# A change to a kernel

A Trainium2 kernel in Tile for eight cores. Each change is traced through the code before it is run; then its result is given, and at the end why.

## The inputs

From the reference program:

~~~python
kernel_name = 'mk_cond_resid_d2_seqx_r2_7f5997'
_drawn_inputs = setup_float32
def setup_float32(seed: int=0):
    np.random.seed(seed)
    _w = jnp.asarray
    def _rec_inputs():
        import jax
        import jax.numpy as jnp
        _rk = jax.random.key(0)
        x = -0.000125 + 0.9999 * jax.random.normal(jax.random.fold_in(_rk, 1), (8, 512, 512), jnp.float32)
        _lenS = 512 - jax.random.randint(jax.random.fold_in(_rk, 7), (8,), 0, max(1, 512 // 4) + 1, jnp.int32)
        _lenS2 = 512 - jax.random.randint(jax.random.fold_in(_rk, 8), (8,), 0, max(1, 512 // 4) + 1, jnp.int32)
        cond_1024 = 0.00513981 + 1.0024 * jax.random.normal(jax.random.fold_in(_rk, 11), (8, 512), jnp.float32)
        return (x, cond_1024)
    x, cond_1024 = _rec_inputs()
    def _L0_cond_setup():
        import jax, jax.numpy as jnp
        import numpy as np
        IN_FEATURES = 512
        OUT_FEATURES = 512
        BATCH = 32
        SEQ = 512
        EPS = 1e-08
        key = jax.random.key(0)
        k1, k2, k3 = jax.random.split(key, 3)
        Efou = jax.random.normal(k1, (BATCH, SEQ, IN_FEATURES), dtype=jnp.float32)
        y = jax.random.normal(k2, (BATCH, IN_FEATURES), dtype=jnp.float32)
        weight = jax.random.normal(k3, (IN_FEATURES, OUT_FEATURES), dtype=jnp.float32)
        return {'Efou': Efou, 'y': y, 'weight': weight}
    _L0_cond_all = _L0_cond_setup()
    _L0_cond_in = {k: v for k, v in _L0_cond_all.items() if k in ('weight',)}
    del _L0_cond_all
    def _L1_cond_setup():
        import jax, jax.numpy as jnp
        import numpy as np
        EPS = 1e-08
        key = jax.random.key(0)
        ks = jax.random.split(key, 8)
        B, S, D, H = (8, 1024, 512, 512)
        scale = 1.0 / np.sqrt(D)
        return {'input_seq': jax.random.normal(ks[0], (B, S, D), dtype=jnp.float32), 'initial_hidden': jax.random.normal(ks[1], (B, H), dtype=jnp.float32), 'W_f': jax.random.normal(ks[2], (H, D), dtype=jnp.float32) * scale, 'b_f': jnp.zeros((H,), dtype=jnp.float32), 'W_i': jax.random.normal(ks[3], (H, D), dtype=jnp.float32) * scale, 'b_i': jnp.zeros((H,), dtype=jnp.float32), 'W_h': jax.random.normal(ks[4], (H, D), dtype=jnp.float32) * scale, 'b_h': jnp.zeros((H,), dtype=jnp.float32)}
    _L1_cond_all = _L1_cond_setup()
    _L1_cond_in = {k: v for k, v in _L1_cond_all.items() if k in ('W_f', 'b_f', 'W_i', 'b_i', 'W_h', 'b_h')}
    del _L1_cond_all
    return {'x': x, 'cond_1024': cond_1024, 'L0_cond_weight': _L0_cond_in['weight'], 'L1_cond_W_f': _L1_cond_in['W_f'], 'L1_cond_b_f': _L1_cond_in['b_f'], 'L1_cond_W_i': _L1_cond_in['W_i'], 'L1_cond_b_i': _L1_cond_in['b_i'], 'L1_cond_W_h': _L1_cond_in['W_h'], 'L1_cond_b_h': _L1_cond_in['b_h']}
def setup_float32(seed=0):
    import zlib
    import numpy as np
    out = dict(_drawn_inputs(seed))
    spreads = {'L1_cond_b_f': (0.0, 0.8), 'L1_cond_b_i': (0.0, 0.8), 'L1_cond_b_h': (0.0, 0.8)}
    factors = {'L1_cond_W_f': 6.228, 'L1_cond_W_i': 7.557, 'L1_cond_W_h': 4.47}
    for name, (base, spread) in spreads.items():
        noise = np.random.default_rng([zlib.crc32(name.encode()), seed]).standard_normal(out[name].shape)
        drawn = base * np.exp(spread * noise) if base else spread * noise
        out[name] = jnp.asarray(drawn.astype(out[name].dtype))
    for name, factor in factors.items():
        out[name] = (out[name] * factor).astype(out[name].dtype)
    return out
def setup_inputs():
    return {k: jnp.asarray(v).astype(jnp.bfloat16) for k, v in setup_float32(0).items()}
~~~

## The kernel

This version passes the check below.

~~~python
import math
from concourse import mybir
import concourse.bass as bass
from concourse.libnrt import (
    PhysicalAddress,
    get_dma_mask_from_physical,
    logical_to_physical_core_id,
)
ACT = mybir.ActivationFunctionType
OP = mybir.AluOpType
ET = mybir.EngineType
BF = mybir.dt.bfloat16
F32 = mybir.dt.float32
F16 = mybir.dt.float16
GATES = ("L1_cond_W_f", "L1_cond_W_i", "L1_cond_W_h")
EPS = 1e-8
SHIFT = 101
UNIT = 2.0**-SHIFT
BIG = 1e23 * UNIT
SCALE = 2.0**38
P = 128
S = 512
D = 512
HC = 256
NH = D // HC
CORES = 8
DIE = 4
NT = D // P
INV = (2, 3)
FIRST = range(8)
ORDER = (0, 2, 1, 3)
def input_shard_spec():
    b = ("core_a", "core_b", "hbm")
    gate = (("core_a", "core_b"), "hbm")
    return {"x": (b, None, None), "cond_1024": (b, None), **{w: gate for w in GATES}}
def _target(arm):
    base = arm.logical - arm.logical % CORES
    return [
        logical_to_physical_core_id(base + r, arm.node_id_4, trn_type="TRN2")
        for r in range(CORES)
    ]
def _sem(n, rank):
    return 10 + FIRST.index(n) if n in FIRST and rank >= DIE else 2 + n
def _engines(arm, phys, ranks):
    return sum(bin(get_dma_mask_from_physical(phys[r], phys[0])).count("1") for r in ranks)
def kernel(tc, ins, outs):
    nc = tc.nc
    out = outs[0]
    x, cond, W = ins["x"], ins["cond_1024"], ins["L0_cond_weight"]
    gate_w = [ins[w] for w in GATES]
    gate_b = [ins["L1_cond_b_f"], ins["L1_cond_b_i"], ins["L1_cond_b_h"]]
    V, A, G, T = nc.vector, nc.scalar, nc.gpsimd, nc.tensor
    with (
        tc.sbuf_pool(name="sb", bufs=1) as sb,
        tc.tile_pool(name="ps", bufs=1, space=bass.MemoryType.PSUM) as ps,
    ):
        def t(name, shape, dt=BF):
            return sb.tile(shape, dt, name=name)
        def bank(tag, bufs):
            def make(name, shape=(P, 512), dt=F32):
                return ps.tile(list(shape), dt, name=name, tag=tag, bufs=bufs)
            return make
        atile, gtile = bank("a", 4), bank("g", 4)
        crow = t("crow", [NT, P])
        cbn = t("cbn", [P, 3 * NT])
        gn = t("gn", [P, 3, 2 * P])
        xn = t("xn", [P, 4, D])
        wn = t("wn", [P, 4, D])
        xv = x[0].rearrange("(c p) i -> p c i", p=P)
        wv = W.rearrange("(k p) o -> p k o", p=P)
        nc.sync.dma_start(out=xn[:, 0:2], in_=xv[:, 0:2])
        nc.sync.dma_start(out=crow[:], in_=cond.rearrange("u (k q) -> (u k) q", q=P))
        nc.sync.dma_start(out=xn[:, 2:4], in_=xv[:, 2:4])
        for g in range(2):
            nc.sync.dma_start(out=gn[:, g], in_=gate_w[g][:, :])
        for ks in (slice(0, 1), slice(1, 2), slice(2, 4)):
            nc.sync.dma_start(out=wn[:, ks], in_=wv[:, ks])
        def load_b(eng, g):
            eng.dma_start(out=cbn[:, g * NT : (g + 1) * NT], in_=gate_b[g].rearrange("(k q) -> q k", q=P))
        load_b(nc.sync, 0)
        ident = t("ident", [P, P])
        ones = t("ones", [P, 512])
        epsc = t("epsc", [P, 1], F32)
        h0 = t("h0", [P, NT], F32)
        cb = t("cb", [P, 3 * NT], F32)
        nb = t("nb", [P, 3 * NT], F32)
        ys = t("ys", [P, NT], F32)
        mine = [t(f"mine{g}", [P, 2 * P]) for g in range(3)]
        every = [t(f"every{g}", [P, CORES, 2 * P]) for g in range(3)]
        xT = t("xT", [P, 4, S])
        ws = t("ws", [P, 4, D])
        wsq = t("wsq", [P, 4, D])
        dl = t("dl", [P, NT], F32)
        tot = t("tot", [P, 3], F32)
        dd = t("dd", [P, NT], F32)
        x1T = t("x1T", [P, 4, S])
        x1m = t("x1m", [P, 2, S])
        dh0 = t("dh0", [P, NT, P])
        pieces = [(hh, st) for hh in range(NH) for st in range(4)]
        big = [t(f"big{n}", [P, CORES, HC]) for n in range(len(pieces))]
        res = [t(f"res{n}", [P, HC]) for n in range(len(pieces))]
        rT = t("rT", [P, 4, D])
        tri = [t(f"tri{hh}", [P, P]) for hh in range(NH)]
        low = t("low", [P, P])
        pre = [t(f"pre{hh}", [P, 2, S + 1], F32) for hh in range(NH)]
        ep = [t(f"ep{hh}", [P, 2, S]) for hh in range(NH)]
        H = [
            dict(
                ab=t(f"ab{n}", [P, 2, S], BF if n in INV else F32),
                q=t(f"q{n}", [P, S]),
                u=t(f"u{n}", [P, S]),
                w=t(f"w{n}", [P, S], F32),
                sF=t(f"sF{n}", [P, 2, S], F32),
                lgF=t(f"lgF{n}", [P, 2, S], F32),
                pre=pre[n // 2][:, n % 2],
                ar=t(f"ar{n}", [P, S], F32),
                ic=t(f"ic{n}", [P, S]),
                cc=t(f"cc{n}", [P, S]),
                er=t(f"er{n}", [P, S]),
                ep=ep[n // 2][:, n % 2],
                rn=t(f"rn{n}", [P, S]),
            )
            for n in range(NT)
        ]
        with (
            tc.collective(
                replica_groups=[list(range(CORES))],
                shared_outs=[b[:] for b in every + big],
                sems=2 + len(pieces) + len(FIRST) + 1,
            ) as cc,
            tc.manual_schedule(engines={ET.PE, ET.Activation, ET.DVE, ET.Pool}),
        ):
            A.preload_act_table_set("natural_log_exp_and_others")
            G.memset(ident[:], 0.0)
            G.affine_select(out=ident[:], in_=ident[:], compare_op=OP.not_equal, fill=1.0, base=0, pattern=[[-1, P]], channel_multiplier=1)
            V.memset(ones[:], 1.0)
            V.memset(epsc[:], EPS)
            for n in range(NT):
                V.memset(H[n]["pre"][:, 0:1], 0.0)
            V.memset(low[:], SCALE)
            all_k = [ones, low]
            for hh in range(NH):
                G.affine_select(out=tri[hh][:], in_=all_k[hh][:, 0:P], compare_op=OP.is_ge, fill=0.0, base=0, pattern=[[1, P]], channel_multiplier=-1)
            warm = atile("warm")
            def warmup(n):
                for _ in range(n):
                    T.matmul(warm[:], ones[:, 0:P], ones[:], start=True, stop=True)
            xp = [gtile(f"xp{k}", (P, 512), BF) for k in range(4)]
            def x_half(k, cs):
                for c in cs:
                    T.transpose(xp[k][:, c * P : (c + 1) * P], xn[:, c, k * P : (k + 1) * P], ident[:])
            mp = []
            def g_turn(g, make):
                mp.append(make(f"mp{g}", (P, 2 * P), BF))
                for k in range(2):
                    T.transpose(mp[g][:, k * P : (k + 1) * P], gn[:, g, k * P : (k + 1) * P], ident[:])
            def share(g, eng):
                eng(mine[g][:], mp[g][:])
                cc.remote_dma_broadcast_einops(every[g][:], mine[g][:], remote_sem=cc.sems[g // 2], repeat="R p f -> S p R f")
            def scaled(k):
                V.tensor_scalar(ws[:, k], wn[:, k], ys[:, k : k + 1], None, OP.mult)
            warmup(4)
            ccp = atile("ccp", (P, NT), BF)
            T.transpose(ccp[:], crow[:], ident[0:NT, 0:NT])
            V.tensor_scalar(ys[:], ccp[:], 1.0 / math.sqrt(D), None, OP.mult)
            V.tensor_copy(h0[:], ccp[:])
            for k in range(4):
                x_half(k, (0, 1))
            x_half(0, (2, 3))
            A.copy(xT[:, 0, :], xp[0][:])
            x_half(1, (2, 3))
            scaled(0)
            g_turn(0, atile)
            share(0, A.copy)
            for k in (2, 3):
                x_half(k, (2, 3))
            V.tensor_copy(xT[:, 1, :], xp[1][:])
            A.copy(xT[:, 2, :], xp[2][:])
            scaled(1)
            g_turn(1, atile)
            share(1, V.tensor_copy)
            A.activation(wsq[:, 1], wn[:, 1], ACT.Square, scale=ys[:, 1:2])
            V.tensor_copy(xT[:, 3, :], xp[3][:])
            G.tensor_tensor(wsq[:, 0], ws[:, 0], ws[:, 0], OP.mult)
            nc.gpsimd.dma_start(out=gn[:, 2], in_=gate_w[2][:, :])
            for g in (1, 2):
                load_b(nc.gpsimd, g)
            x1p = [atile(f"x1p{o}") for o in range(4)]
            def mix(k, o):
                T.matmul(x1p[o][:], ws[:, k, o * P : (o + 1) * P], xT[:, k, :], start=(k == 0), stop=(k == 3))
            for o in range(4):
                mix(0, o)
            for o in range(4):
                mix(1, o)
            for k in (2, 3):
                scaled(k)
            A.activation(wsq[:, 2], wn[:, 2], ACT.Square, scale=ys[:, 2:3])
            V.tensor_tensor(wsq[:, 3], ws[:, 3], ws[:, 3], OP.mult)
            mix(2, 0)
            vps = gtile("vps")
            for q in range(4):
                for v in range(4):
                    T.matmul(vps[:, v : v + 1], wsq[:, q, v * P : (v + 1) * P], ones[:, 0:1], start=(q == 0 and v == 0), stop=(q == 3 and v == 3))
            mix(3, 0)
            for o in (1, 2, 3):
                mix(2, o)
                mix(3, o)
            A.activation(dl[:], vps[:, 0:NT], ACT.Ln, bias=epsc[:])
            A.activation(dd[:], dl[:], ACT.Exp, scale=-0.5)
            for o in (1, 3):
                A.activation(x1m[:, o // 2], x1p[o][:], ACT.Identity, scale=dd[:, o : o + 1])
            for o in (0, 2):
                V.scalar_tensor_tensor(x1T[:, o], x1p[o][:], dd[:, o : o + 1], xT[:, o], OP.mult, OP.add)
            V.tensor_tensor(x1T[:, 1], x1m[:, 0], xT[:, 1], OP.add)
            def gate(p, g, n, ks):
                for k in ks:
                    w = every[g][:, 2 * n + k // 2, (k % 2) * P : (k % 2 + 1) * P]
                    T.matmul(p[:], w, x1T[:, k], start=(k == ORDER[0]), stop=(k == ORDER[-1]))
            def bias(g, n):
                return cb[:, g * NT + n : g * NT + n + 1]
            def sigmoid(p, g, n):
                A.activation(H[n]["ab"][:, g], p[:], ACT.Sigmoid, bias=bias(g, n))
            def sums(n):
                h = H[n]
                V.scalar_tensor_tensor(h["sF"][:, 0], h["ab"][:, 0], EPS, h["ab"][:, 1], OP.add, OP.add)
                V.scalar_tensor_tensor(h["sF"][:, 1], h["sF"][:, 0], EPS, h["ab"][:, 0], OP.mult, OP.add)
            def exps(p, g, n):
                A.activation(H[n]["ab"][:, g], p[:], ACT.Exp, scale=-1.0, bias=nb[:, g * NT + n : g * NT + n + 1])
            def invert(n):
                ab = H[n]["ab"][:]
                V.tensor_scalar(ab, ab, BIG, UNIT, OP.min, OP.add)
            def widen(n):
                V.tensor_scalar(H[n]["u"][:], H[n]["ab"][:, 1], EPS / UNIT, 1.0, OP.mult, OP.add)
            def product(n):
                V.tensor_tensor(H[n]["q"][:], H[n]["ab"][:, 0], H[n]["u"][:], OP.mult)
            def scale_b(n):
                G.tensor_scalar(H[n]["w"][:], H[n]["ab"][:, 1], 1.0 / EPS, 0.0, OP.mult, OP.add)
            def sum_b(n):
                H[n]["s"] = gtile(f"s{n}")
                T.matmul(H[n]["s"][:], ident[:], H[n]["ab"][:, 1], start=True, stop=False)
            def sum_q(n):
                T.matmul(H[n]["s"][:], ident[:], H[n]["q"][:], start=False, stop=True)
            def sum_F(n):
                G.tensor_tensor(H[n]["sF"][:, 1], H[n]["q"][:], H[n]["w"][:], OP.add)
            def log_s(n):
                A.activation(H[n]["lgF"][:, 0], H[n]["s"][:], ACT.Ln, scale=SCALE, accum_out=tot[:, 0:1] if n == 3 else None)
            def log_F(n):
                A.activation(H[n]["lgF"][:, 1], H[n]["sF"][:, 1], ACT.Ln, scale=EPS * SCALE, accum_out=tot[:, 1:2] if n == 3 else None)
            def sums_pool(n):
                h = H[n]
                V.scalar_tensor_tensor(h["sF"][:, 0], h["ab"][:, 0], EPS, h["ab"][:, 1], OP.add, OP.add)
                G.tensor_scalar(h["w"][:], h["ab"][:, 1], EPS, EPS, OP.add, OP.mult)
                G.tensor_tensor(h["sF"][:, 1], h["ab"][:, 0], h["w"][:], OP.add)
            def logs(n):
                h = H[n]
                A.activation(h["lgF"][:], h["sF"][:], ACT.Ln)
            def prefix(n, lo=0, hi=S):
                h = H[n]
                first = h["pre"][:, lo : lo + 1] if lo else 0.0
                V.tensor_tensor_scan(h["pre"][:, 1 + lo : 1 + hi], h["lgF"][:, 1, lo:hi], h["lgF"][:, 0, lo:hi], first, OP.add, OP.subtract)
            def cand(n):
                h = H[n]
                cp = atile(f"cp{n}")
                gate(cp, 2, n, ORDER)
                return cp
            def cand_dve(n, cp, lo=0, hi=S):
                h = H[n]
                V.scalar_tensor_tensor(h["ic"][:, lo:hi], cp[:, lo:hi], bias(2, n), h["ab"][:, 0 if n in INV else 1, lo:hi], OP.add, OP.mult)
            def cand_act(n, cp, lo=0, hi=S):
                A.activation(H[n]["cc"][:, lo:hi], cp[:, lo:hi], ACT.Identity, bias=bias(2, n))
            def cand_pool(n, lo=0, hi=S):
                h = H[n]
                G.tensor_tensor(h["ic"][:, lo:hi], h["cc"][:, lo:hi], h["ab"][:, 0, lo:hi], OP.mult)
            def argument(n, eng, lo=0, hi=S):
                h = H[n]
                eng.tensor_tensor(h["ar"][:, lo:hi], h["pre"][:, lo:hi], h["lgF"][:, 0, lo:hi], OP.add)
            def decay(n, lo=0, hi=S):
                h = H[n]
                A.activation(h["er"][:, lo:hi], h["ar"][:, lo:hi], ACT.Exp, scale=-1.0, bias=tot[:, 2:3] if n == 3 else h["pre"][:, S : S + 1])
            def weigh(n, lo=0, hi=S):
                h = H[n]
                V.tensor_tensor(h["rn"][:, lo:hi], h["ic"][:, lo:hi], h["er"][:, lo:hi], OP.mult)
            def carry(hh, lo=0, hi=S):
                A.activation(ep[hh][:, :, lo:hi], pre[hh][:, :, 1 + lo : 1 + hi], ACT.Exp)
            ops = {}
            def base(hh, st):
                op = ops[hh, st] = gtile(f"op{hh}{st}", (P, HC))
                for ht in range(2):
                    T.matmul(op[:, ht * P : (ht + 1) * P], x1T[:, 2 * hh + ht, st * P : (st + 1) * P], ident[:], start=(ht == 0), stop=False)
            def carried(hh, st, stop=False):
                op = ops[hh, st]
                for ht in range(2):
                    n = 2 * hh + ht
                    T.matmul(op[:, ht * P : (ht + 1) * P], H[n]["ep"][:, st * P : (st + 1) * P], dh0[:, n], start=False, stop=(stop and ht == 1))
            def head(hh, st):
                base(hh, st)
                carried(hh, st)
            def tail(hh, st, *ks):
                for k in ks or range(st + 1):
                    T.matmul(ops[hh, st][:], (tri[hh] if k == st else all_k[hh])[:, 0:P], rT[:, k, hh * HC : (hh + 1) * HC], start=False, stop=(k == st))
            def place(n):
                hh, st = pieces[n]
                return out[:, st * P : (st + 1) * P, hh * HC : (hh + 1) * HC].rearrange("b p o -> p b o")
            def send(n):
                for arm in tc.SwitchCoreId([ET.Pool], n=512):
                    if arm.logical % CORES == 0:
                        if n == 1:
                            nc.gpsimd.dma_start(out=place(n)[:, 0], in_=res[n][:])
                        continue
                    phys = _target(arm)
                    to = PhysicalAddress.from_phys(phys[0], node_id=arm.node_id_4)
                    rank = arm.logical % CORES
                    cc.remote_dma(
                        big[n][:, rank],
                        res[n][:],
                        remote_sem=cc.sems[_sem(n, rank)],
                        local_sem=cc.sems[-1],
                        pid=to.pnc,
                        routing_id=to.rid,
                        dma_engine_mask=get_dma_mask_from_physical(int(arm) % 128, phys[0]),
                    )
                    if n == len(pieces) - 1:
                        cc.wait_inc(
                            cc.sems[-1],
                            len(pieces) * _engines(arm, phys, [rank]),
                            acquire_for_writing=[r[:] for r in res],
                            block_collective=True,
                        )
            rt = {}
            def banks(hh, *groups):
                for sts in groups:
                    bank = atile(f"rt{hh}{sts[0]}", (P, len(sts), HC), BF)
                    for j, st in enumerate(sts):
                        rt[hh, st] = bank[:, j]
                    rt[hh, sts] = bank[:]
            def turn(hh, *sts):
                for ht in range(2):
                    for st in sts:
                        T.transpose(rt[hh, st][:, ht * P : (ht + 1) * P], H[2 * hh + ht]["rn"][:, st * P : (st + 1) * P], ident[:])
            def turned(hh, st, evac):
                at = slice(st[0], st[-1] + 1) if isinstance(st, tuple) else st
                evac(rT[:, at, hh * HC : (hh + 1) * HC], rt[hh, st])
            def piece(hh, st, eng):
                n = 4 * hh + st
                eng(res[n][:], ops[hh, st][:])
                send(n)
            def gates(n, fn):
                gp = [gtile(f"gp{n}{g}") for g in range(2)]
                for g in range(2):
                    gate(gp[g], g, n, ORDER)
                    if fn:
                        fn(gp[g], g, n)
                return gp
            gp = [gtile(f"gp0{g}") for g in range(2)]
            cc.wait_inc(cc.sems[0], 32, acquire=[every[g][:] for g in range(2)])
            for g in range(2):
                gate(gp[g], g, 0, ORDER[:1])
            g_turn(2, gtile)
            share(2, V.tensor_copy)
            cc.wait_inc(cc.sems[1], 16, acquire=[every[2][:]])
            V.tensor_tensor(x1T[:, 3], x1m[:, 1], xT[:, 3], OP.add)
            for k in ORDER[1:]:
                for g in range(2):
                    gate(gp[g], g, 0, [k])
            V.tensor_copy(cb[:], cbn[:])
            V.tensor_scalar(nb[:], cbn[:], -1.0, -SHIFT * math.log(2.0), OP.mult, OP.add)
            for n in range(NT):
                V.tensor_scalar(dh0[:, n], ident[:], h0[:, n : n + 1], None, OP.mult)
            A.preload_act_table_set("sigmoid_and_others")
            kept = []
            def keep_warm(n):
                kept.append(gtile(f"keep{len(kept)}"))
                for _ in range(n):
                    T.matmul(kept[-1][:], ones[:, 0:P], ones[:], start=True, stop=True)
            for g in range(2):
                sigmoid(gp[g], g, 0)
            sums(0)
            gates(1, sigmoid)
            sums_pool(1)
            A.preload_act_table_set("natural_log_exp_and_others")
            cps = [cand(n) for n in range(2)]
            for n in range(2):
                cand_dve(n, cps[n])
            gp = {n: gates(n, None) for n in INV}
            logs(0)
            logs(1)
            one, two, three, four, rest = (0, P), (P, 2 * P), (2 * P, 3 * P), (3 * P, S), (2 * P, S)
            copy = V.tensor_copy
            prefix(0)
            argument(0, G, *one)
            argument(0, G, P, S)
            for g in range(2):
                exps(gp[2][g], g, 2)
            decay(0, *one)
            prefix(1)
            argument(1, V, *one)
            exps(gp[3][0], 0, 3)
            argument(1, G, P, S)
            decay(1, *one)
            carry(0, *one)
            invert(2)
            scale_b(2)
            weigh(0, *one)
            widen(2)
            weigh(1, *one)
            product(2)
            exps(gp[3][1], 1, 3)
            sum_b(2)
            banks(0, (0,))
            turn(0, 0)
            head(0, 0)
            turned(0, 0, copy)
            sum_F(2)
            tail(0, 0)
            sum_q(2)
            cps.append(atile("cp2"))
            gate(cps[2], 2, 2, ORDER[:2])
            decay(0, P, S)
            invert(3)
            scale_b(3)
            widen(3)
            sum_b(3)
            decay(1, P, S)
            weigh(0, P, S)
            weigh(1, P, S)
            product(3)
            gate(cps[2], 2, 2, ORDER[2:3])
            banks(0, (1,), (2, 3))
            turn(0, 1)
            base(0, 1)
            piece(0, 0, A.copy)
            sum_F(3)
            carry(0, P, 3 * P)
            sum_q(3)
            turned(0, 1, copy)
            turn(0, 2, 3)
            carried(0, 1)
            tail(0, 1)
            turned(0, (2, 3), copy)
            log_s(2)
            log_F(2)
            piece(0, 1, copy)
            prefix(2)
            log_s(3)
            head(0, 2)
            tail(0, 2)
            gate(cps[2], 2, 2, ORDER[3:])
            cps.append(cand(3))
            base(0, 3)
            tail(0, 3, 0, 1, 2)
            log_F(3)
            argument(2, G, *one)
            piece(0, 2, A.copy)
            carry(0, *four)
            carried(0, 3)
            tail(0, 3, 3)
            G.tensor_tensor(tot[:, 2:3], tot[:, 1:2], tot[:, 0:1], OP.subtract)
            for part in (two, three, four):
                argument(2, G, *part)
            prefix(3, *one)
            argument(3, V, *one)
            for n in (3, 2):
                cand_dve(n, cps[n], *one)
            for n in INV:
                decay(n, *one)
            for n in (3, 2):
                weigh(n, *one)
            piece(0, 3, A.copy)
            carry(1, *one)
            prefix(3, *two)
            argument(3, G, *two)
            banks(1, (0,))
            keep_warm(1)
            turn(1, 0)
            head(1, 0)
            turned(1, 0, copy)
            tail(1, 0)
            cand_act(2, cps[2], P, S)
            cand_pool(2, *two)
            cand_dve(3, cps[3], *two)
            prefix(3, *three)
            argument(3, G, *three)
            for n in INV:
                decay(n, *two)
                weigh(n, *two)
            prefix(3, *four)
            piece(1, 0, A.copy)
            carry(1, *two)
            cand_pool(2, *three)
            cand_pool(2, *four)
            keep_warm(1)
            banks(1, (1,), (2,), (3,))
            turn(1, 1)
            head(1, 1)
            tail(1, 1, 0)
            turned(1, 1, copy)
            cand_dve(3, cps[3], *three)
            tail(1, 1, 1)
            for n in INV:
                decay(n, *three)
            piece(1, 1, A.copy)
            for n in INV:
                weigh(n, *three)
            argument(3, V, *four)
            cand_dve(3, cps[3], *four)
            base(1, 2)
            tail(1, 2, 0, 1)
            turn(1, 2)
            base(1, 3)
            tail(1, 3, 0, 1)
            carry(1, *three)
            turned(1, 2, copy)
            carried(1, 2)
            tail(1, 2, 2)
            tail(1, 3, 2)
            for n in INV:
                decay(n, *four)
                weigh(n, *four)
            piece(1, 2, A.copy)
            carry(1, *four)
            turn(1, 3)
            carried(1, 3)
            turned(1, 3, copy)
            tail(1, 3, 3)
            piece(1, 3, A.copy)
            for arm in tc.SwitchCoreId([ET.Pool, ET.SP], n=512):
                if arm.logical % CORES:
                    continue
                phys = _target(arm)
                for n in range(len(pieces)):
                    view = place(n)
                    if n != 1:
                        nc.sync.dma_start(out=view[:, 0], in_=res[n][:])
                    for ranks in (range(1, DIE), range(DIE, CORES)) if n in FIRST else (range(1, CORES),):
                        lo, hi = ranks[0], ranks[-1] + 1
                        cc.wait_inc(cc.sems[_sem(n, lo)], _engines(arm, phys, ranks), acquire=[big[n][:, lo:hi]])
                        nc.sync.dma_start(out=view[:, lo:hi], in_=big[n][:, lo:hi])
~~~

## The check

Each version is built for the chip and then run in the instruction-level simulator with its race detector on. The run must end, and the outputs must be finite and agree with the reference within bounds. A version can fail by a data race, a semaphore race, a deadlock, NaN or inf, wrong values, a read of memory that it has not written, or a refusal by the build. The simulator fills memory that was never written with NaN and refuses most reads of bytes that still belong to an earlier tile. Tile gives a tile its slot at its first write; tiles of one tag take their slots in the order in which the code first writes them, while other ready work may be reordered; a deadlock over slots is found when the kernel is built. The race detector takes semaphore waits and drains, with what follows from them, as order. Queue order serves between TensorE's matmuls and transposes, except in the row-tile case below; on another engine it does not order a compute instruction's write after an earlier compute instruction's read, whatever the distance. It also counts as data races, when nothing orders them, two engines on one PSUM bank and 32-partition quadrant, reads included; two matmuls from different row tiles of one tiling mode into one bank and quadrant; and two Pool instructions in which different Q7 cores both read or both write the same 16 partitions, the cores being counted from each operand's start partition. A wait on an engine's compute instruction covers its earlier compute instructions. Most reads of SBUF or PSUM bytes last written under another tensor's name are refused, padding included.

## Change 1, to the kernel above

~~~diff
--- before.py
+++ after.py
@@ -91,7 +91,7 @@
         ws = t("ws", [P, 4, D])
         wsq = t("wsq", [P, 4, D])
         dl = t("dl", [P, NT], F32)
-        tot = t("tot", [P, 3], F32)
+        tot = t("tot", [P, 2, 3], F32)
         dd = t("dd", [P, NT], F32)
         x1T = t("x1T", [P, 4, S])
         x1m = t("x1m", [P, 2, S])
@@ -243,9 +243,9 @@
             def sum_F(n):
                 G.tensor_tensor(H[n]["sF"][:, 1], H[n]["q"][:], H[n]["w"][:], OP.add)
             def log_s(n):
-                A.activation(H[n]["lgF"][:, 0], H[n]["s"][:], ACT.Ln, scale=SCALE, accum_out=tot[:, 0:1] if n == 3 else None)
+                A.activation(H[n]["lgF"][:, 0], H[n]["s"][:], ACT.Ln, scale=SCALE, accum_out=tot[:, n - 2, 0:1])
             def log_F(n):
-                A.activation(H[n]["lgF"][:, 1], H[n]["sF"][:, 1], ACT.Ln, scale=EPS * SCALE, accum_out=tot[:, 1:2] if n == 3 else None)
+                A.activation(H[n]["lgF"][:, 1], H[n]["sF"][:, 1], ACT.Ln, scale=EPS * SCALE, accum_out=tot[:, n - 2, 1:2])
             def sums_pool(n):
                 h = H[n]
                 V.scalar_tensor_tensor(h["sF"][:, 0], h["ab"][:, 0], EPS, h["ab"][:, 1], OP.add, OP.add)
@@ -276,10 +276,12 @@
                 eng.tensor_tensor(h["ar"][:, lo:hi], h["pre"][:, lo:hi], h["lgF"][:, 0, lo:hi], OP.add)
             def decay(n, lo=0, hi=S):
                 h = H[n]
-                A.activation(h["er"][:, lo:hi], h["ar"][:, lo:hi], ACT.Exp, scale=-1.0, bias=tot[:, 2:3] if n == 3 else h["pre"][:, S : S + 1])
+                A.activation(h["er"][:, lo:hi], h["ar"][:, lo:hi], ACT.Exp, scale=-1.0, bias=tot[:, n - 2, 2:3] if n in INV else h["pre"][:, S : S + 1])
             def weigh(n, lo=0, hi=S):
                 h = H[n]
                 V.tensor_tensor(h["rn"][:, lo:hi], h["ic"][:, lo:hi], h["er"][:, lo:hi], OP.mult)
+            def total(n):
+                G.tensor_tensor(tot[:, n - 2, 2:3], tot[:, n - 2, 1:2], tot[:, n - 2, 0:1], OP.subtract)
             def carry(hh, lo=0, hi=S):
                 A.activation(ep[hh][:, :, lo:hi], pre[hh][:, :, 1 + lo : 1 + hi], ACT.Exp)
             ops = {}
@@ -431,34 +433,37 @@
             piece(0, 0, A.copy)
             sum_F(3)
             carry(0, P, 3 * P)
-            sum_q(3)
             turned(0, 1, copy)
-            turn(0, 2, 3)
             carried(0, 1)
             tail(0, 1)
-            turned(0, (2, 3), copy)
+            sum_q(3)
+            turn(0, 2, 3)
             log_s(2)
             log_F(2)
             piece(0, 1, copy)
-            prefix(2)
+            turned(0, (2, 3), copy)
             log_s(3)
             head(0, 2)
+            gate(cps[2], 2, 2, ORDER[3:])
             tail(0, 2)
-            gate(cps[2], 2, 2, ORDER[3:])
+            prefix(2, *one)
+            argument(2, G, *one)
+            total(2)
+            prefix(2, *two)
             cps.append(cand(3))
             base(0, 3)
             tail(0, 3, 0, 1, 2)
             log_F(3)
-            argument(2, G, *one)
             piece(0, 2, A.copy)
             carry(0, *four)
             carried(0, 3)
             tail(0, 3, 3)
-            G.tensor_tensor(tot[:, 2:3], tot[:, 1:2], tot[:, 0:1], OP.subtract)
+            total(3)
             for part in (two, three, four):
                 argument(2, G, *part)
             prefix(3, *one)
             argument(3, V, *one)
+            prefix(2, *rest)
             for n in (3, 2):
                 cand_dve(n, cps[n], *one)
             for n in INV:
~~~

### Trace

1. The diff, hunk by hunk.
 - `tot` becomes `[P, 2, 3]` F32, 24 bytes a partition in place of 12.
 - `log_s` and `log_F` always accumulate, into `tot[:, n - 2, 0:1]` and `tot[:, n - 2, 1:2]`.
 - `decay` takes `tot[:, n - 2, 2:3]` as bias for both n of `INV`.
 - `total(n)` is a new Pool subtraction on `tot`.
 - In the schedule `sum_q(3)` and `turn(0, 2, 3)` come after `tail(0, 1)`; `turned(0, (2, 3), copy)` comes after `piece(0, 1, copy)`; `gate(cps[2], ..., ORDER[3:])` comes before `tail(0, 2)`.
 - `prefix(2)` is split into `*one`, `*two` and `*rest`. `argument(2, G, *one)` is moved up, `total(2)` is added, and `prefix(2, *rest)` is placed after `argument(3, V, *one)`. Touched: `pre[1][:, 0]`, `ar2`, tags "a" and "g".

2. `tot` first. Calls with n = 2 give index 0, with n = 3 index 1. Columns 0 and 1 of each row are written by `log_s(n)` and `log_F(n)`, and column 2 by `total(n)`. For n = 2: `log_s(2)`, `log_F(2)`, later `total(2)`, and `decay(2, *one)` after that. For n = 3: `log_s(3)`, `log_F(3)`, `total(3)`, then `decay(3, *one)`. Is `log_s` or `log_F` called for n = 0 or 1, which would give a negative index? No: those heads use `logs(n)`, and `decay(0)`, `decay(1)` take the `pre` column. The operands are `[P, 1]` F32 in SBUF; the Trainium skill's ScalarE page allows a `[128,1]` pointer bias and an accumulator output. Pool touches only SBUF here. Every new `tot` read has an earlier writer under the same name.

3. Is the new bias for head 2 the right value? The scan adds `lgF[:, 1]` and subtracts `lgF[:, 0]`, so `pre[S]` is the sum of column 1 less the sum of column 0. `total(2)` computes `tot[..1] - tot[..0]`, the same quantity up to rounding. It also removes the need to finish the scan before `decay(2, *one)`, which explains why the scan could be deferred.

4. PE and slot order. Does moving `sum_q(3)` break the `s3` group? `sum_b(3)` opens it with `start=True` in its own bank, `sum_q(3)` closes it, and `log_s(3)` follows both. The "g" tiles are first written in the order s2, op00, s3, op01, op02, op03, as before. The last readers of op00 and s2, `piece(0, 0)` and `log_s(2)`, both stand before `head(0, 2)`, so two slots come free for op02 and op03. The "a" order cp2, rt01, rt02, cp3 is unchanged, and cp3 follows the release of rt00 through `turned(0, 0, copy)`. `turned(0, (2, 3))` on Vector needs only `turn(0, 2, 3)`, and `piece(0, 1, copy)` before it needs only `tail(0, 1)`. No cycle appears.

5. `gate(cps[2], 2, 2, ORDER[3:])` ahead of `tail(0, 2)`: `ORDER[3:]` is k = 3, which carries `stop`. cp2 and op02 lie in different banks, and no read of cp2 comes before the gate. That move is harmless.

6. Now the split scan, with columns of `pre` for head 2, which is `pre[1][:, 0]`, 513 wide. `V.memset(H[n]["pre"][:, 0:1], 0.0)` writes column 0. `prefix` writes `h["pre"][:, 1 + lo : 1 + hi]`.
 - `prefix(2, *one)`: columns 1 to 128.
 - `prefix(2, *two)`: columns 129 to 256, initial value from column 128, already written.
 - `prefix(2, *rest)`, `rest = (2 * P, S)`: columns 257 to 512, initial value from column 256.
 The pieces cover the row and chain correctly among themselves.

7. Do the readers fall behind their writers? `argument` reads `h["pre"][:, lo:hi]`.
 - `argument(2, G, *one)` reads 0 to 127, after `prefix(2, *one)`: covered.
 - In `for part in (two, three, four): argument(2, G, *part)`, part two reads 128 to 255; columns 129 to 255 come from `prefix(2, *two)`, issued before: covered.
 - Part three reads 256 to 383. Column 256 is covered; 257 to 383 belong to `prefix(2, *rest)`.
 - Part four reads 384 to 511, all of `prefix(2, *rest)`.
 The printed order is `total(3)`, the loop, `prefix(3, *one)`, `argument(3, V, *one)`, and only then `prefix(2, *rest)`. So parts three and four come before the sole writer of those columns.

8. Could the scheduler put the scan first anyway? Dependencies are taken in the order in which the code is traced. A read traced before the write makes the later write wait for it as a write after a read. So `prefix(2, *rest)` is made to wait for the Pool reads, never the reverse. This also means the two are ordered, so it is not a race.

9. Has anything else written these bytes? `pre1` is a named tile in a pool with `bufs=1`; its other writers are the column 0 memset and head 3's row `pre[1][:, 1]`. `carry(1, ...)` only reads. So columns 257 to 511 of head 2 hold the simulator's NaN fill when Pool reads them. That happens on every schedule.

10. What follows if that read were let through: `ar2` at 257 to 511 would be NaN, `decay(2, *three)` would give NaN in `er`, then `rn`, then the last two sequence tiles of the second half of the output. The root event is the Pool read of never-written bytes.

11. Remaining places. `carry(1, *one)` reads `pre[1][:, :, 1:129]`, and the later carries come after `prefix(2, *rest)`. `prefix(3, ...)` reaches only head 3. Sending and waiting code is untouched, so semaphore counts stand. The added 12 bytes a partition are small.

12. Weighing: accumulators, slots, banks and semaphores hold. One certain fault remains, `argument(2, G, *three)` reading columns 257 to 383 of `pre` before `prefix(2, *rest)` writes them. It is met before any output is complete. The forecast is a read of never-written memory; a report as NaN is the nearby alternative, since the fill is NaN.

Verdict before the run: it reads memory that it has not written, or goes out of bounds (chance of passing: 3 in 100).

### Result

The version read memory that it had not written, or went out of bounds.

~~~text
concourse.bass_interp.WorkerFailure: Worker process crashed during simulation: 1 (exit code 1), 2 (exit code 1), 3 (exit code 1), 4 (exit code 1), 5 (exit code 1), 6 (exit code 1), 7 (exit code 1), 8 (exit code 1)
Worker 1 raised RuntimeError: Attempt to read data for sbuf tensor pre1_157 (id: 54) accessed memory that's partially uninitialized
(The other workers' errors are in this exception's `raised`, and on stderr.)
~~~

## Trying a fix

Step 7 already finds this fault. The tensor `pre1_157` (id: 54), read partially uninitialized according to Worker 1, is its `pre[1]`. A repair must place Pool's parts three and four after `prefix(2, *rest)`; moving those reads keeps the deferred scan that the change wants.

~~~diff
--- before.py
+++ after.py
@@ -460,9 +460,10 @@
             tail(0, 3, 3)
             total(3)
-            for part in (two, three, four):
-                argument(2, G, *part)
+            argument(2, G, *two)
             prefix(3, *one)
             argument(3, V, *one)
             prefix(2, *rest)
+            for part in (three, four):
+                argument(2, G, *part)
             for n in (3, 2):
                 cand_dve(n, cps[n], *one)
~~~

Part two reads columns 128 to 255, all written by then; parts three and four now follow the writer of 257 to 512. Their consumers `decay(2, *three)` and `decay(2, *four)` still come later, and Pool waits only for earlier Vector work. No tile, slot or count changes. The remaining risk is a fault in the moved TensorE work or the accumulated bias that the stopped run hid; both read as sound. Chance of passing: 92 in 100.

The patched version passed the check.

The run confirms that the patched version passes the simulated check; it was not run on a chip. The patch cures the fault and gives up no part of the change. The forecast's "Pool waits only for earlier Vector work" is false: `argument` also reads `h["lgF"][:, 0, lo:hi]`, which `log_s(2)` writes on the Activation engine. The alternative, `prefix(2, *rest)` ahead of the loop, would put that piece before `prefix(3, *one)` and `argument(3, V, *one)` on Vector, where the change wants it after them.

## Why change 1 failed

The deciding rule is the checker's refusal of a read of bytes that nothing has written. Code order fixes which access comes first, so a scan piece printed after its reader cannot supply it. In the kernel before the change an unsplit `prefix(2)` stood before every `argument(2, ...)`, which protected these lines.

A chip would be harmed: Pool would add whatever those SBUF bytes held, and `decay(2, *three)` and later would carry it into the second half of the output (not run).

The trace in hindsight. The forecast was right, and for the right cause. Step 7 decided it, and step 9 excluded any other writer. Both hold. The result settles step 12's doubt between an unwritten read and a NaN report: the refusal came first. Step 8 rests on dependencies following the traced order. Since the patched version passes with the same `tot`, bank, slot and `gate(cps[2], ...)` moves, the finding of steps 2 to 5 that these moves break nothing is borne out for the simulator, though the run does not show which slot each tile took; nothing about a chip follows from that.

To carry over. When one scan is split into column pieces and a piece is deferred, list the columns each piece writes and check every later reader's slice, with the offset of one, against the pieces already issued at that point.
